# A change to a kernel

A Trainium2 kernel in raw Bass. Each change is traced through the code before it is run; then its result is given, and at the end why.

## The inputs

From the reference program:

~~~python
kernel_name = 'mk_prb_d1_jaxref_r4_e9536c'
_drawn_inputs = setup_inputs
def setup_inputs(seed: int=0):
    np.random.seed(seed)
    _w = jnp.asarray
    def _L0_attn_setup():
        import jax, jax.numpy as jnp
        import numpy as np
        D_MODEL = 256
        N_HEADS = 16
        D_HEAD = D_MODEL // N_HEADS
        B, T = (2, 512)
        EPS = 1e-05
        key = jax.random.key(seed)
        ks = jax.random.split(key, 5)
        s = 1.0 / np.sqrt(D_MODEL)
        return {'x': jax.random.normal(ks[0], (B, T, D_MODEL), dtype=jnp.float32), 'W_q': jax.random.normal(ks[1], (D_MODEL, D_MODEL), dtype=jnp.float32) * s, 'W_k': jax.random.normal(ks[2], (D_MODEL, D_MODEL), dtype=jnp.float32) * s, 'W_v': jax.random.normal(ks[3], (D_MODEL, D_MODEL), dtype=jnp.float32) * s, 'W_o': jax.random.normal(ks[4], (D_MODEL, D_MODEL), dtype=jnp.float32) * s, 'gn_weight': jnp.ones((D_MODEL,), dtype=jnp.float32), 'gn_bias': jnp.zeros((D_MODEL,), dtype=jnp.float32)}
    _L0_attn_in = _L0_attn_setup()
    def _L0_ffn_setup():
        import jax, jax.numpy as jnp
        import numpy as np
        D, H, O, E, TOPK = (256, 1024, 256, 8, 2)
        B, L = (2, 512)
        ROUTE_SCALE = 1.0
        key = jax.random.key(seed)
        ks = jax.random.split(key, 7)
        gb = float(np.sqrt(6.0 / (E + D)))
        return {'x': jax.random.normal(ks[0], (B, L, D), dtype=jnp.float32), 'gate_w': jax.random.uniform(ks[1], (E, D), jnp.float32, -gb, gb), 'gate_b': jnp.zeros((E,), jnp.float32), 'w1': jax.random.normal(ks[2], (E, D, H), jnp.float32) * 0.02, 'b1': jnp.zeros((E, H), jnp.float32), 'w2': jax.random.normal(ks[3], (E, H, O), jnp.float32) * 0.02, 'b2': jnp.zeros((E, O), jnp.float32)}
    _L0_ffn_in = _L0_ffn_setup()
    _d = {'L0_attn_x': _L0_attn_in['x'], 'L0_attn_W_q': _L0_attn_in['W_q'], 'L0_attn_W_k': _L0_attn_in['W_k'], 'L0_attn_W_v': _L0_attn_in['W_v'], 'L0_attn_W_o': _L0_attn_in['W_o'], 'L0_attn_gn_weight': _L0_attn_in['gn_weight'], 'L0_attn_gn_bias': _L0_attn_in['gn_bias'], 'L0_ffn_gate_w': _L0_ffn_in['gate_w'], 'L0_ffn_gate_b': _L0_ffn_in['gate_b'], 'L0_ffn_w1': _L0_ffn_in['w1'], 'L0_ffn_b1': _L0_ffn_in['b1'], 'L0_ffn_w2': _L0_ffn_in['w2'], 'L0_ffn_b2': _L0_ffn_in['b2']}
    _x0 = _d['L0_attn_x']
    _d['L0_attn_x'] = jax.random.normal(jax.random.fold_in(jax.random.key(seed), 1), (4, 1024, 256), dtype=_x0.dtype)
    del _x0
    return _d
def setup_inputs(seed=0):
    import zlib
    import numpy as np
    out = dict(_drawn_inputs(seed))
    spreads = {'L0_attn_gn_weight': (1.0, 0.2),
     'L0_attn_gn_bias': (0.0, 0.1),
     'L0_ffn_gate_b': (0.0, 0.721),
     'L0_ffn_b1': (0.0, 0.474),
     'L0_ffn_b2': (0.0, 0.1)}
    factors = {}
    for name, (base, spread) in spreads.items():
        noise = np.random.default_rng([zlib.crc32(name.encode()), seed]).standard_normal(out[name].shape)
        drawn = base * np.exp(spread * noise) if base else spread * noise
        out[name] = jnp.asarray(drawn.astype(out[name].dtype))
    for name, factor in factors.items():
        out[name] = (out[name] * factor).astype(out[name].dtype)
    return out
~~~

## The kernel

This version passes the check below. Parts that the changes do not touch are left out, as marked.

~~~python
from contextlib import ExitStack
import numpy as np
import concourse.bass as bass
from concourse import mybir
F32 = mybir.dt.float32
FR = mybir.dt.float32r
BF16 = mybir.dt.bfloat16
I32 = mybir.dt.int32
ALU = mybir.AluOpType
ACT = mybir.ActivationFunctionType
AX = mybir.AxisListType.X
P = 128
B, T, D = 4, 1024, 256
KC = D // P
NT = B * T // P
CB = T // P
H, DH = 16, 16
HP = P // DH
HB = 4
NB = H // HB
QH = 2
QR = QH * DH
E, F = 8, 1024
FC = F // P
SLOT = 256
SJ = SLOT // P
# ... lines 27 to 29 left out
GRP = 4
NG = NT // GRP
BIG = 1e30
W = D + 2
PASSES = ((0, 0), (0, 1), (1, 0))
# ... lines 35 to 59 left out
    at, where = 0, {}
# ... lines 61 to 64 left out
def run_steps(eng, first, last, lo, hi, step):
    for i in range(first, lo):
        step(i, i % 2)
    assert lo % 2 == 0 and hi % 2 == 0
    with eng.Fori(lo // 2, hi // 2) as pair:
        step(pair * 2, 0)
        step(pair * 2 + 1, 1)
    for i in range(hi, last):
        step(i, i % 2)
def within(n, count):
    return not isinstance(n, int) or 0 <= n < count
def wait(eng, sem, value):
    if isinstance(value, int) and value <= 0:
        return
    eng.wait_ge(sem, value)
def build(nc, where, x, wq_t, wkv_t, wo_t, gn, gate_t, gate_b, w1, w2, b1, b2, const, out):
# ... lines 81 to 86 left out
    with ExitStack() as ctx:
        def sb(name, shape, dt=F32):
            return ctx.enter_context(nc.sbuf_tensor(name, shape, dt))
        def sem(name):
            return ctx.enter_context(nc.semaphore(name))
        class Arena:
            def __init__(self, name, words, dt):
                self.t, self.words, self.at = sb(name, [P, words], dt), words, 0
            def __call__(self, *dims):
                n = int(np.prod(dims))
                a = self.t[:, self.at:self.at + n]
                self.at += n
                assert self.at <= self.words, (self.at, self.words)
                names = "abcd"[:len(dims)]
                if len(dims) > 1:
                    a = a.rearrange(f"p ({' '.join(names)}) -> p {' '.join(names)}",
                                    **{k: v for k, v in zip(names, dims)})
                return a
        cst = sb("cst", [P, const.shape[1]])
        C = {k: cst[:, a:b] for k, (a, b) in where.items()}
        ident = C["ident"]
        decay = C["decay"].rearrange("p (c i) -> p c i", c=KC)
        xn = sb("xn", [P, NT, D])
        y_t = xn[:].rearrange("p t (c i) -> p t c i", c=KC)
# ... lines 111 to 120 left out
        token_sets = sb("token_sets", [P, 2, P], BF16)
        mask_bf = sb("mask_bf", [P, NT * E], BF16)
# ... lines 123 to 130 stand in the diff
        logit_t = sb("logit_t", [E, 2, GRP * P])
        stats = sb("stats", [P, 2, GRP, 6])
# ... lines 133 to 135 left out
        rt = [ff(NT, E) for _ in range(6)]
        rs = sb("rs", [P, 6, NT])
        slot_expert = sb("slot_expert", [P, NS])
# ... lines 139 to 187 stand in the diff
        sums = ff(NT // 4, 4, D)
        assert NS % 2 == 1
# ... lines 190 to 194 left out
        ps = ctx.enter_context(nc.psum_tensor("ps", [P, 8, 512], F32))
        s = {}
        for name in (
            "consts_in gn_in wq_in wkv_in wo_in small_in w_split_h w_split_l zeroed spare_rows_out "
# ... lines 199 to 206 stand in the diff
            "h_psum h_f h_h h_l ys_psum ys_sum ys_sb pair_slot pairs_out spare out_sb out_done"
        ).split():
# ... lines 209 to 211 left out
        def _(sp):
# ... lines 213 to 244 left out
            sp.wait_ge(s["xt_psum"], 1)
            tokens_stage(2, 0)
            def chunk_step(i, par):
                if within(i + 3, NT):
                    wait(sp, s["xt_psum"], i + 2)
                    tokens_stage(i + 3, 1 - par)
                if within(i + 2, NT):
# ... lines 252 to 263 stand in the diff
                sp.dma_start(w1_raw[par], w1[e].rearrange("a p n -> (a p) n")).then_inc(s[f"w1_in{par}"], 16)
# ... lines 265 to 270 stand in the diff
                             xs_slots[bass.ds(sl, 1)].rearrange("a p d -> (a p) d")).then_inc(s[f"xs_in{par}"], 16)
            def bias_load(sl, par):
                e = expert(sl)
# ... lines 274 to 287 stand in the diff
            sp.wait_ge(s["pairs_out"], 32 * NS)
# ... lines 289 to 294 left out
            sp.wait_ge(s["spare_rows_out"], 16 * NS)
# ... lines 296 to 303 stand in the diff
            for n, dst in enumerate((wq, wkv, wo)):
                pool.wait_ge(s["w_split_h"], n + 1)
                flat = dst[:].rearrange("p s k n -> p s (k n)")
                nc.gpsimd.tensor_tensor(flat[:, 1], w_raw[n], flat[:, 0].bitcast(F32), ALU.subtract).then_inc(s["w_split_l"], 1)
            pool.wait_ge(s["spare_rows_out"], 16 * NS)
            def chunk_scatter(n, par):
                wait(pool, s["fence"], n)
                pool.wait_ge(s[f"rc{par}"], (n - par) * 24 + 48)
                nc.gpsimd.tensor_tensor(fence_out[:, 0:1], eps_col[:], eps_col[:], ALU.add).then_inc(s["fence"], 1)
                for k in range(2):
# ... lines 314 to 340 stand in the diff
                wait(pool, s["fence"], NT + sl)
                nc.gpsimd.tensor_tensor(fence_out[:, 0:1], eps_col[:], eps_col[:], ALU.add).then_inc(s["fence"], 1)
                for j in range(SJ):
# ... lines 344 to 350 stand in the diff
            def ln_std(g, par):
# ... lines 352 to 364 left out
            def step(g, par):
                if within(g + 1, NG):
                    ln_std(g + 1, 1 - par)
                if within(g, NG):
                    ln_copies(g, par)
                if within(g - 1, NG):
                    ln_logit_copy(g - 1, 1 - par)
            def proj_weight_high(n):
                dst, name = ((wq, "wq_in"), (wkv, "wkv_in"), (wo, "wo_in"))[n]
                act.wait_ge(s[name], 16)
                nc.scalar.activation(dst[:].rearrange("p s k n -> p s (k n)")[:, 0], w_raw[n], ACT.Copy).then_inc(s["w_split_h"], 1)
# ... lines 376 to 379 left out
            def w_high(k, sl, par):
                raw, parts_ = ((w1_raw, w1_r), (w2_raw, w2_r))[k]
# ... lines 382 to 444 stand in the diff
                nc.scalar.activation(xs_r[:, 0], ps[:, par, :], ACT.Copy).then_inc(s["xst_h"], 1)
# ... lines 446 to 457 left out
            def slot_step(sl, par):
# ... lines 459 to 465 left out
                hidden_high(sl, FC // 2 - 1)
# ... lines 467 to 478 stand in the diff
            nc.scalar.activation(gn_t[:, 5], gn_t[:, 4], ACT.Sqrt, bias=eps_col[:, 0:1]).then_inc(s["gn_std"], 1)
            run_steps(act, 2, NS, 2, NS - 1, slot_step)
            act.wait_ge(s["gn_ab"], 2)
            act.wait_ge(s["ys_psum"], NS - 1)
            scale = gn_ab[:, 0].rearrange("p b h c -> p (b h) c")
            shift = gn_ab[:, 1].rearrange("p b h c -> p (b h) c")
            def norm_half(hb):
                for c in range(KC):
                    nc.scalar.activation(y_t[:, hb * 4:hb * 4 + 4, c], y_t[:, hb * 4:hb * 4 + 4, c], ACT.Identity,
                                         scale=scale[:, hb:hb + 1, c], bias=shift[:, hb:hb + 1, c]).then_inc(s["yn_f"], 1)
# ... lines 489 to 495 left out
        def _(pe):
            pe.wait_ge(s["consts_in"], 16)
            pe.wait_ge(s["small_in"], 32)
            def parts(out_ap, lhs, rhs, start, stop, **kw):
                for n, (a, b) in enumerate(PASSES):
                    last = pe.matmul(out_ap, lhs(a), rhs(b), start=start and n == 0, stop=stop and n == 2, **kw)
                return last
# ... lines 503 to 528 left out
            for g in range(NG + 2):
# ... lines 530 to 536 stand in the diff
            def key_value_projection(n, par):
                pe.wait_ge(s["xt_h"], n + 1)
                pe.wait_ge(s["xt_l"], n + 1)
                for m, (a, b) in enumerate(PASSES):
                    for k in range(KC):
                        last = pe.matmul(ps[:, 4, :], xt[:, par, a, k * P:(k + 1) * P], wkv[:, b, k, :],
# ... lines 543 to 635 stand in the diff
            pe.wait_ge(s["w_split_l"], 3)
            key_value_projection(0, 0)
            query_projection(0, 0)
# ... lines 639 to 658 stand in the diff
                pe.wait_ge(s["xst_h"], sl + 1)
                pe.wait_ge(s["xst_l"], sl + 1)
                for hp in range(FC // 2):
                    wait(pe, s["h_f"], (sl - 1) * (FC // 2) + hp + 1 if not isinstance(sl, int) or sl else 0)
                    for o in range(2):
                        for m, (a, b) in enumerate(PASSES):
                            for k in range(KC):
                                at = k * F + (2 * hp + o) * P
# ... lines 667 to 670 left out
            def layer2(sl, par):
# ... lines 672 to 674 left out
                for hc in range(FC):
                    if hc % 2 == 0:
                        pe.wait_ge(s["h_l"], sl * (FC // 2) + hc // 2 + 1)
                    for j in range(SJ):
                        at = hc * SLOT + j * P
# ... lines 680 to 682 left out
            def slot_step(sl, par):
                layer1(sl, par)
# ... lines 685 to 694 stand in the diff
            pe.wait_ge(s["ys_sb"], 1)
            pe.matmul(ps[:, 6, 0:2 * B * KC], C["group_mean"], gn_t[:, 0:2].rearrange("p a b c -> p (a b c)"),
# ... lines 697 to 699 left out
            pe.wait_ge(s["xst_l"], NS)
            pe.wait_ge(s["h_f"], NS * (FC // 2))
# ... lines 702 to 714 left out
        def _(dve):
# ... lines 716 to 752 left out
            def chained(ins):
                count[0] += 1
                ins.then_inc(s["dve_route"], 1)
                dve.wait_ge(s["dve_route"], count[0])
# ... lines 757 to 768 left out
            by_expert = rest.rearrange("p t e -> p (t e)").rearrange("p (e t) -> p e t", e=E)
# ... lines 770 to 774 left out
                V.tensor_tensor(shifted, logits[:], over_e(peak), ALU.subtract).then_inc(s["route"], 1)
# ... lines 776 to 783 left out
            def gate_values():
                chained(V.tensor_copy(pair_info[:, :, :, 0], C["token_no"].unsqueeze(2).to_broadcast([P, NT, 2])))
                dve.wait_ge(s["route_exp"], 1)
# ... lines 787 to 789 left out
                for k, onehot in enumerate((first, second)):
                    chained(V.tensor_tensor(tmp, probs, onehot, ALU.mult))
                    chained(V.tensor_reduce(pair_info[:, :, k, 1], tmp, AX, ALU.add))
# ... lines 793 to 799 stand in the diff
                last_t = upto[:, :, NT - 1]
# ... lines 801 to 809 left out
                chained(V.scalar_tensor_tensor(base, base, float(SLOT), before, ALU.mult, ALU.subtract))
# ... lines 811 to 817 stand in the diff
                    chained(V.tensor_reduce(rs[:, 4 + k], tmp, AX, ALU.add))
                    V.tensor_copy(rows2[:, :, k], rs[:, 4 + k]).then_inc(s["rows_done"], 1)
            def experts_of_slots():
# ... lines 821 to 823 left out
                chained(V.tensor_scalar(slot_expert[:], slot_expert[:], float(E - 1), None, ALU.min))
# ... lines 825 to 857 stand in the diff
                dve.wait_ge(s["u_psum"], m + 1)
                dve.wait_ge(s["st_f"], m + 1)
# ... lines 860 to 909 stand in the diff
            second_expert()
# ... lines 911 to 925 stand in the diff
                dve.wait_ge(s["xst_h"], sl + 1)
                wait(dve, s["h_psum"], FC // 2 * sl)
                V.tensor_tensor(xs_r[:, 1], ps[:, par, :], xs_r[:, 0].bitcast(F32), ALU.subtract).then_inc(s["xst_l"], 1)
# ... lines 929 to 943 left out
                V.tensor_copy(pair_slot[:, par], xs[:, par, :, D]).then_inc(s["pair_slot"], 1)
# ... lines 945 to 950 left out
            def slot_step(sl, par):
# ... lines 952 to 955 left out
                for hp in range(FC // 2):
# ... lines 957 to 959 left out
                    V.tensor_tensor(h_r[:, 1, cols], h_f[hp], h_r[:, 0, cols].bitcast(F32), ALU.subtract).then_inc(s["h_l"], 1)
                    if hp == 1:
                        pair_copy(sl, par)
# ... lines 963 to 974 stand in the diff
            gn_count = [0]
# ... lines 976 to 1050 left out
~~~

## The check

Each version is built for the chip and then run in the instruction-level simulator with its race detector on. The run must end, and the outputs must be finite and agree with the reference within bounds. A version can fail by a data race, a semaphore race, a deadlock, NaN or inf, wrong values, a read of memory that it has not written, or a refusal by the build. The simulator fills memory that was never written with NaN and refuses most reads of bytes that still belong to an earlier tile.

## Change 1, to the kernel above

~~~diff
--- before.py
+++ after.py
@@ -123,8 +123,8 @@
         eps_col = sb("eps_col", [P, 1])
         fence_out = sb("fence_out", [P, 1])
         spare_rows = sb("spare_rows", [P, SJ, W])
-        fr = Arena("arena_r", 22016, FR)
-        ff = Arena("arena_f", 12352, F32)
+        fr = Arena("arena_r", 21504, FR)
+        ff = Arena("arena_f", 12864, F32)
         w_raw = [ff(KC * cols) for cols in (D, 2 * D, D)]
         x_grp = ff(2, GRP, D)
         x_grp_t = ff(2, KC, GRP * P)
@@ -139,49 +139,44 @@
         re = sb("re", [P, 6, E])
         rk = sb("rk", [P, E, NK])
         rse = ff(NS, E)
+        after_route = ff.at
         ff.at = 0
         x_chunk = [sb(f"x_chunk{i}", [P, D]) for i in range(2)]
         pair_chunk = [sb(f"pair_chunk{i}", [P, 2, W]) for i in range(2)]
         row_chunk = [sb(f"row_chunk{i}", [P, 2], I32) for i in range(2)]
+        xt = fr(2, 2, KC * P)
+        early = 2 * KC * F + 2 * SJ * W + 2 * (FC + D + SJ)
+        assert ff.at <= after_route
+        ff.at = early
+        s_f = ff(NB, HB * P)
+        assert ff.at <= after_route
+        ff.at = after_route
         kq_f = ff(2, 2 * D)
-        v_f = ff(2, D)
-        s_f = ff(NB, HB * P)
-        y_f = ff(2, D)
+        v_pad = ff(2, H * 2 * DH)
+        kq_t = ff(2, 2, KC * P)
+        q_diag = ff(2, KC, QH * P)
         state_f = ff(KC, P)
         state_t = ff(KC, P)
-        xt = fr(2, 2, KC * P)
-        v_wide = fr(2, NB, HB * P)
-        diag_at = fr.at
-        q_diag = fr(2, 2, KC, QH * P)
-        fr.at = diag_at + 2 * KC * F
-        kq_t = fr(2, 2, 2, KC * P)
-        k_r = fr(2, 2, D)
-        fr.at = diag_at + 4 * KC * F
-        s_r = fr(2, 2, NB, HB * P)
-        state_r = fr(2, KC * P)
-        def v_part(par, part, g0=0, groups=NB):
-            return bass.AP(v_wide.tensor, v_wide[:, par, g0, part * DH:part * DH + 1].offset,
-                           [list(v_wide.ap[0]), [HB * P, groups], [P + 2 * DH, HB], [1, DH]])
+        def v_own(par, c=None):
+            pairs = H // QH if c is None else HP // QH
+            return bass.AP(v_pad.tensor, v_pad[:, par, (c or 0) * HP * 2 * DH:(c or 0) * HP * 2 * DH + 1].offset,
+                           [list(v_pad.ap[0]), [QH * 2 * DH, pairs], [3 * DH, QH], [1, DH]])
         y_stats = sb("y_stats", [P, KC, NT, 6])
-        after_f = ff.at
+        ff.at = 0
+        w1_raw, w2_raw = [ff(KC * F)], [ff(FC * D)]
         xs = ff(2, SJ, W)
         b1_slot = ff(2, FC)
         b2_slot = ff(2, D)
         gate_slot = ff(2, SJ)
-        raw_at = ff.at
-        w1_raw, w2_raw = [ff(KC * F), None], [ff(FC * D), None]
-        w2_raw[1] = ff(FC * D)
-        pair_slot = sb("pair_slot", [P, 2, SJ], I32)
-        ff.at = 0
-        w1_raw[1] = ff(KC * F)
+        assert ff.at == early
+        w1_raw.append(ff(KC * F))
+        w2_raw.append(ff(FC * D))
         h_f = [ff(2 * SLOT), ff(2 * SLOT)] + [pair_chunk[i][:].rearrange("p k w -> p (k w)")[:, 0:2 * SLOT] for i in range(2)]
         ys = ff(SJ * D)
-        assert ff.at <= after_f
+        pair_slot = sb("pair_slot", [P, 2, SJ], I32)
         fr.at = 0
         xs_r = fr(2, KC * SLOT)
         h_r = fr(2, FC * SLOT)
-        assert fr.at <= diag_at
-        fr.at = diag_at
         w1_r, w2_r = [fr(2, KC * F), None], [fr(2, FC * D), None]
         w1_r[1], w2_r[1] = fr(2, KC * F), fr(2, FC * D)
         ff.at = 0
@@ -199,8 +194,8 @@
             "x_in0 x_in1 x_in2 x_in3 x_in4 x_in5 x_in6 x_in7 "
             "ln_stats ln_var ln_std ln_rstd ln_xg ln_t_psum ln_t_sb ln_logit_psum ln_logit_t ln_back_psum ln_logit ln_xn "
             "route dve_route route_exp route_mask route_psum rows_done route_done tables_done "
-            "xc0 xc1 rc0 rc1 xt_psum xt_h xt_l kv_psum q_psum k_f k_h k_l v_f v_h v_l q_f kqt_psum kqt_h kqt_l q_diag "
-            "s_psum s_f s_h s_l_pool s_l_dve y_psum across_done u_psum st_t st_f st_h st_l y_f yt_psum y_t y_stats "
+            "xc0 xc1 rc0 rc1 xt_psum xt_h xt_l kv_psum q_psum k_f q_f v kt_psum qt_psum k_t q_t q_diag "
+            "s_psum s_f y_psum across_done u_psum st_t st_f y_t y_stats "
             "fence scat0 scat1 r_zero "
             "gn_chain gn_avg_psum gn_var gn_std gn_ab yn_f yn_h yn_l o_psum sums_x sums_in0 sums_in1 sums_in2 sums_in3 sums_in4 sums_in5 sums_in6 sums_in7 "
             "xs_in0 xs_in1 bias_in0 bias_in1 w1_in0 w1_in1 w2_in0 w2_in1 w1_h w1_l w2_h w2_l xst_psum xst_h xst_l "
@@ -252,12 +247,9 @@
                     wait(sp, s[f"scat{par}"], (i - par) * 16 + 32)
                     pairs_stage(i + 2, par)
             run_steps(sp, 0, NT, 4, 28, chunk_step)
-            sp.wait_ge(s["route_done"], 1)
-            for par in range(2):
-                sp.wait_ge(s[f"scat{par}"], 16 * NT)
             def expert(sl):
                 return bass.ds(sp.value_load(expert_of[0:1, bass.ds(sl, 1)], min_val=0, max_val=E - 1), 1)
-            def slot_load(sl, par):
+            def weights_load(sl, par):
                 e = expert(sl)
                 wait(sp, s["w1_h"], sl - 1)
                 wait(sp, s["w1_l"], sl - 1)
@@ -265,6 +257,7 @@
                 wait(sp, s["w2_h"], sl - 1)
                 wait(sp, s["w2_l"], sl - 1)
                 sp.dma_start(w2_raw[par], w2[e].rearrange("a p n -> (a p) n")).then_inc(s[f"w2_in{par}"], 16)
+            def rows_load(sl, par):
                 wait(sp, s["xst_psum"], sl - 1)
                 wait(sp, s["pair_slot"], sl - 1)
                 sp.dma_start(xs[:, par].rearrange("p j d -> p (j d)"),
@@ -274,14 +267,19 @@
                 wait(sp, s["ys_sb"], sl - 1)
                 sp.dma_start(b1_slot[:, par], b1[e].rearrange("a p n -> (a p) n")).then_inc(s[f"bias_in{par}"], 16)
                 sp.dma_start(b2_slot[:, par], b2[e].to_broadcast([P, D])).then_inc(s[f"bias_in{par}"], 16)
-            slot_load(0, 0)
+            sp.wait_ge(s["route_done"], 1)
+            weights_load(0, 0)
+            for par in range(2):
+                sp.wait_ge(s[f"scat{par}"], 16 * NT)
+            rows_load(0, 0)
             bias_load(0, 0)
-            sp.wait_ge(s["s_l_pool"], NB // 2 * NT)
-            sp.wait_ge(s["s_l_dve"], NB // 2 * NT)
-            slot_load(1, 1)
+            sp.wait_ge(s["y_psum"], NT)
+            weights_load(1, 1)
+            rows_load(1, 1)
             def slot_step(sl, par):
                 if within(sl + 2, NS):
-                    slot_load(sl + 2, par)
+                    weights_load(sl + 2, par)
+                    rows_load(sl + 2, par)
                 if within(sl + 1, NS):
                     bias_load(sl + 1, 1 - par)
             run_steps(sp, 0, NS, 2, NS - 3, slot_step)
@@ -296,8 +294,7 @@
         @block.gpsimd
         def _(pool):
             nc.gpsimd.memset(spare_rows[:], 0.0).then_inc(s["zeroed"], 1)
-            nc.gpsimd.memset(state_r.bitcast(F32), 0.0).then_inc(s["r_zero"], 1)
-            nc.gpsimd.memset(v_wide.bitcast(F32), 0.0).then_inc(s["r_zero"], 1)
+            nc.gpsimd.memset(v_pad, 0.0).then_inc(s["r_zero"], 1)
             pool.wait_ge(s["consts_in"], 16)
             pool.wait_ge(s["zeroed"], 1)
             nc.gpsimd.tensor_copy(spare_rows[:, :, D:D + 1], C["spare_no"].unsqueeze(2)).then_inc(s["spare"], 1)
@@ -314,27 +311,7 @@
                     nc.gpsimd.indirect_dma_start(
                         xs_rows, bass.IndirectOffsetOnAxis(ap=row_chunk[par][:, k:k + 1], axis=0),
                         pair_chunk[par][:, k, :], None).then_inc(s[f"scat{par}"], 16)
-            def score_low(i, par, g):
-                pool.wait_ge(s["s_h"], NB * i + g + 1)
-                wait(pool, s["y_psum"], i - 1)
-                nc.gpsimd.tensor_tensor(s_r[:, par, 1, g], s_f[:, g],
-                                        s_r[:, par, 0, g].bitcast(F32), ALU.subtract).then_inc(s["s_l_pool"], 1)
-            def step(i, par):
-                n, np_ = i + 1, 1 - par
-                if within(i, NT):
-                    score_low(i, par, 0)
-                if within(i, NT):
-                    score_low(i, par, 2)
-                if within(i - 1, NT):
-                    pool.wait_ge(s["st_h"], i)
-                    nc.gpsimd.tensor_tensor(state_r[:, 1], state_f.rearrange("p c i -> p (c i)"),
-                                            state_r[:, 0].bitcast(F32), ALU.subtract).then_inc(s["st_l"], 1)
-                if within(i + 2, NT):
-                    chunk_scatter(i + 2, par)
-                if within(n, NT):
-                    pool.wait_ge(s["k_h"], n + 1)
-                    nc.gpsimd.tensor_tensor(k_r[:, np_, 1], kq_f[:, np_, 0:D], k_r[:, np_, 0].bitcast(F32), ALU.subtract).then_inc(s["k_l"], 1)
-            run_steps(pool, -2, NT, 4, 28, step)
+            run_steps(pool, 0, NT, 4, 28, chunk_scatter)
             def rows_scatter(sl, par):
                 pool.wait_ge(s["ys_sb"], sl + 1)
                 pool.wait_ge(s["sums_x"], 16)
@@ -344,7 +321,6 @@
                     nc.gpsimd.indirect_dma_start(
                         sum_rows, bass.IndirectOffsetOnAxis(ap=pair_slot[:, par, j:j + 1], axis=0),
                         ys[:, j * D:(j + 1) * D], None, compute_op=ALU.add).then_inc(s["pairs_out"], 16)
-            step(NT, NT % 2)
             run_steps(pool, 0, NS, 2, NS - 1, rows_scatter)
         @block.scalar
         def _(act):
@@ -382,63 +358,56 @@
                 act.wait_ge(s[f"w{k + 1}_in{par}"], (sl - par) * 8 + 16)
                 wait(act, s["ys_psum"] if k else s["h_psum"], sl - 1 if k else FC // 2 * (sl - 1))
                 nc.scalar.activation(parts_[par][:, 0], raw[par], ACT.Copy).then_inc(s[f"w{k + 1}_h"], 1)
-            def score_high(i, par, g):
-                act.wait_ge(s["s_f"], NB * i + g + 1)
-                wait(act, s["y_psum"], i - 1)
-                nc.scalar.activation(s_r[:, par, 0, g], s_f[:, g], ACT.Copy).then_inc(s["s_h"], 1)
+            def tokens_high(n, par):
+                act.wait_ge(s["xt_psum"], n + 1)
+                wait(act, s["kv_psum"], n - 1)
+                wait(act, s["q_psum"], n - 1)
+                nc.scalar.activation(xt[:, par, 0], ps[:, 4, 0:D], ACT.Copy).then_inc(s["xt_h"], 1)
+            def values(n, par):
+                act.wait_ge(s["k_f"], n + 1)
+                wait(act, s["u_psum"], n - 1)
+                wait(act, s["y_psum"], n - 1)
+                nc.scalar.activation(v_own(par), ps[:, 4, D:2 * D].rearrange("p (g o d) -> p g o d", o=QH, d=DH), ACT.Copy).then_inc(s["v"], 1)
+            def keys_back(n, par):
+                act.wait_ge(s["kt_psum"], n + 1)
+                wait(act, s["s_psum"], NB * (n - 1))
+                nc.scalar.activation(kq_t[:, par, 0], ps[:, 6, 0:D], ACT.Copy).then_inc(s["k_t"], 1)
+            def queries_back(n, par):
+                act.wait_ge(s["qt_psum"], n + 1)
+                wait(act, s["across_done"], n - 1)
+                nc.scalar.activation(kq_t[:, par, 1], ps[:, 5, D:2 * D], ACT.Copy).then_inc(s["q_t"], 1)
+            def diagonal_queries(n, par):
+                act.wait_ge(s["qt_psum"], n + 1)
+                wait(act, s["s_psum"], NB * (n - 1))
+                for o in range(QH):
+                    nc.scalar.activation(q_diag[:, par, :, o * P:(o + 1) * P], ps[:, 5, D:2 * D].rearrange("p (c i) -> p c i", c=KC),
+                                         ACT.Copy, scale=C["own_head"][:, o:o + 1]).then_inc(s["q_diag"], 1)
+            def output_back(n, par):
+                act.wait_ge(s["y_psum"], n + 1)
+                act.wait_ge(s[f"rc{par}"], (n - par) * 24 + 48)
+                nc.scalar.activation(y_t[:, bass.ds(n, 1)].rearrange("p a c i -> p (a c i)"), ps[:, 7, 0:D], ACT.Copy).then_inc(s["y_t"], 1)
             def chunk(i, par):
-                n, np_ = i + 1, 1 - par
+                if within(i - 1, NT):
+                    output_back(i - 1, 1 - par)
                 if within(i, NT):
-                    score_high(i, par, 0)
-                if within(n, NT):
-                    act.wait_ge(s["kqt_psum"], n + 1)
-                    wait(act, s["across_done"], n - 1)
-                    nc.scalar.activation(kq_t[:, np_, :, 0], ps[:, 5, :].rearrange("p (w n) -> p w n", w=2), ACT.Copy).then_inc(s["kqt_h"], 1)
+                    queries_back(i, par)
+                if within(i + 1, NT):
+                    values(i + 1, 1 - par)
+                if within(i + 1, NT):
+                    keys_back(i + 1, 1 - par)
+                if within(i + 1, NT):
+                    diagonal_queries(i + 1, 1 - par)
                 if within(i + 2, NT):
-                    m = i + 2
-                    act.wait_ge(s["xt_psum"], m + 1)
-                    wait(act, s["q_psum"], m - 1)
-                    nc.scalar.activation(xt[:, par, 0], ps[:, 4, 0:256], ACT.Copy).then_inc(s["xt_h"], 1)
-                if isinstance(i, int) and i == -2:
-                    act.wait_ge(s["r_zero"], 2)
-                    act.wait_ge(s["route"], 1)
-                    nc.scalar.activation(rt[2], rt[1], ACT.Exp).then_inc(s["route_exp"], 1)
-                if within(i, NT):
-                    score_high(i, par, 1)
-                if within(i, NT):
-                    score_high(i, par, 2)
-                if within(n, NT):
-                    act.wait_ge(s["kqt_l"], n + 1)
-                    wait(act, s["s_psum"], NB * (n - 1))
-                    for o in range(QH):
-                        nc.scalar.activation(q_diag[:, np_, :, :, o * P:(o + 1) * P], kq_t[:, np_, 1].rearrange("p s (c i) -> p s c i", c=KC),
-                                             ACT.Copy, scale=C["own_head"][:, o:o + 1]).then_inc(s["q_diag"], 1)
-                if within(i - 1, NT):
-                    act.wait_ge(s["st_f"], i + 1)
-                    act.wait_ge(s["across_done"], i)
-                    nc.scalar.activation(state_r[:, 0], state_f.rearrange("p c i -> p (c i)"), ACT.Copy).then_inc(s["st_h"], 1)
-                if within(i, NT):
-                    score_high(i, par, 3)
-                if isinstance(i, int) and i == NT - 1:
-                    w_high(0, 0, 0)
-                if within(i - 2, NT):
-                    m = i - 2
-                    act.wait_ge(s["yt_psum"], m + 1)
-                    nc.scalar.activation(y_t[:, bass.ds(m, 1)].rearrange("p a c i -> p (a c i)"), ps[:, 6, 0:256], ACT.Copy).then_inc(s["y_t"], 1)
-                if within(n, NT):
-                    act.wait_ge(s["v_f"], n + 1)
-                    wait(act, s["y_psum"], n - 1)
-                    nc.scalar.activation(v_part(np_, 0), v_f[:, np_].rearrange("p (g h d) -> p g h d", g=NB, h=HB), ACT.Copy).then_inc(s["v_h"], 1)
-                if within(n, NT):
-                    act.wait_ge(s["k_f"], n + 1)
-                    wait(act, s["u_psum"], n - 1)
-                    nc.scalar.activation(k_r[:, np_, 0], kq_f[:, np_, 0:D], ACT.Copy).then_inc(s["k_h"], 1)
-                if within(i + 2, NT):
-                    m = i + 2
-                    act.wait_ge(s["k_f"], m + 1)
-                    wait(act, s["v_l"], m - 1)
-                    nc.scalar.activation(v_f[:, par], ps[:, 4, D:2 * D], ACT.Copy).then_inc(s["v_f"], 1)
-            run_steps(act, -2, NT, 4, 28, chunk)
+                    tokens_high(i + 2, par)
+            chunk(-2, 0)
+            act.wait_ge(s["route"], 1)
+            nc.scalar.activation(rt[2], rt[1], ACT.Exp).then_inc(s["route_exp"], 1)
+            act.wait_ge(s["r_zero"], 1)
+            chunk(-1, 1)
+            run_steps(act, 0, NT, 4, 28, chunk)
+            w_high(0, 0, 0)
+            w_high(1, 0, 0)
+            chunk(NT, NT % 2)
             def xs_high(sl, par):
                 act.wait_ge(s["xst_psum"], sl + 1)
                 wait(act, s["h_psum"], FC // 2 * sl)
@@ -467,12 +436,7 @@
                 if within(sl + 1, NS):
                     xs_high(sl + 1, 1 - par)
                     w_high(1, sl + 1, 1 - par)
-            act.wait_ge(s["across_done"], NT)
-            w_high(1, 0, 0)
             xs_high(0, 0)
-            chunk(NT, NT % 2)
-            chunk(NT + 1, 1 - NT % 2)
-            act.wait_ge(s["st_l"], NT)
             slot_step(0, 0)
             slot_step(1, 1)
             act.wait_ge(s["gn_var"], 1)
@@ -530,7 +494,7 @@
                 ln_step(g, g % 2)
             def x_transposes(n, par):
                 pe.wait_ge(s[f"xc{par}"], (n - par) * 8 + 16)
-                wait(pe, s["v_f"], n)
+                wait(pe, s["v"], n)
                 for k in range(KC):
                     last = pe.transpose(ps[:, 4, k * P:(k + 1) * P], x_chunk[par][:, k * P:(k + 1) * P], ident)
                 last.then_inc(s["xt_psum"], 1)
@@ -543,93 +507,95 @@
                                          start=(m == 0 and k == 0), stop=(m == 2 and k == KC - 1))
                 last.then_inc(s["kv_psum"], 1)
             def query_projection(n, par):
-                wait(pe, s["kqt_h"], n)
-                wait(pe, s["kqt_l"], n)
+                pe.wait_ge(s["xt_h"], n + 1)
+                pe.wait_ge(s["xt_l"], n + 1)
+                wait(pe, s["q_t"], n)
+                wait(pe, s["q_diag"], QH * n)
                 for m, (a, b) in enumerate(PASSES):
                     for k in range(KC):
                         last = pe.matmul(ps[:, 5, 0:D], xt[:, par, a, k * P:(k + 1) * P], wq[:, b, k, :],
                                          start=(m == 0 and k == 0), stop=(m == 2 and k == KC - 1))
                 last.then_inc(s["q_psum"], 1)
-            def kq_transposes(n, par):
+            def slot_transposes(sl, par):
+                pe.wait_ge(s[f"xs_in{par}"], (sl - par) * 8 + 16)
+                wait(pe, s["xst_h"], sl - 1)
+                wait(pe, s["xst_l"], sl - 1)
+                for k in range(KC):
+                    for j in range(SJ):
+                        last = pe.transpose(ps[:, par, (k * SJ + j) * P:(k * SJ + j + 1) * P], xs[:, par, j, k * P:(k + 1) * P], ident)
+                last.then_inc(s["xst_psum"], 1)
+            def key_transposes(n, par):
                 pe.wait_ge(s["k_f"], n + 1)
+                wait(pe, s["st_t"], min(n, NT - 1) if isinstance(n, int) else n)
+                for c in range(KC):
+                    last = pe.transpose(ps[:, 6, c * P:(c + 1) * P], kq_f[:, par, c * P:(c + 1) * P], ident)
+                last.then_inc(s["kt_psum"], 1)
+            def query_transposes(n, par):
                 pe.wait_ge(s["q_f"], n + 1)
-                for c in range(2 * KC):
-                    last = pe.transpose(ps[:, 5, c * P:(c + 1) * P], kq_f[:, par, c * P:(c + 1) * P], ident)
-                last.then_inc(s["kqt_psum"], 1)
+                for c in range(KC):
+                    last = pe.transpose(ps[:, 5, (KC + c) * P:(KC + c + 1) * P], kq_f[:, par, (KC + c) * P:(KC + c + 1) * P], ident)
+                last.then_inc(s["qt_psum"], 1)
             def scores(n, par):
-                pe.wait_ge(s["kqt_h"], n + 1)
-                pe.wait_ge(s["kqt_l"], n + 1)
+                pe.wait_ge(s["k_t"], n + 1)
                 pe.wait_ge(s["q_diag"], QH * (n + 1))
                 for c in range(KC):
-                    for m, (a, b) in enumerate(PASSES):
-                        for g in range(NB):
-                            rows = slice(g * QR, (g + 1) * QR)
-                            if c == 0 and m == 0:
-                                wait(pe, s["s_f"], NB * (n - 1) + g + 1 if not isinstance(n, int) or n > 0 else 0)
-                            last = pe.matmul(ps[:, g, c * QH * P:(c + 1) * QH * P], kq_t[rows, par, 0, a, c * P:(c + 1) * P],
-                                             q_diag[rows, par, b, c], start=(m == 0), stop=(m == 2))
-                            if c == KC - 1 and m == 2:
-                                last.then_inc(s["s_psum"], 1)
+                    for g in range(NB):
+                        rows = slice(g * QR, (g + 1) * QR)
+                        if c == 0:
+                            wait(pe, s["s_f"], NB * (n - 1) + g + 1 if not isinstance(n, int) or n > 0 else 0)
+                        last = pe.matmul(ps[:, g, c * QH * P:(c + 1) * QH * P], kq_t[rows, par, 0, c * P:(c + 1) * P],
+                                         q_diag[rows, par, c], start=True, stop=True)
+                        if c == KC - 1:
+                            last.then_inc(s["s_psum"], 1)
             def across(n, par):
-                wait(pe, s["st_h"], n)
-                wait(pe, s["st_l"], n)
-                wait(pe, s["y_f"], n)
-                y_bank = ps[:, 7, :].rearrange("p (h s d) -> p h s d", h=H, s=2)
+                pe.wait_ge(s["st_f"], n + 1)
+                pe.wait_ge(s["q_t"], n + 1)
+                wait(pe, s["y_t"], n)
                 for c in range(KC):
-                    heads = y_bank[:, c * HP:(c + 1) * HP]
-                    both = state_r[:, :, c * P:(c + 1) * P].rearrange("p s (h d) -> p h s d", h=HP)
-                    pe.matmul(heads, kq_t[:, par, 1, 0, c * P:(c + 1) * P], both, start=(c == 0), stop=False, skip_group_check=True)
-                    last = pe.matmul(heads[:, :, 0], kq_t[:, par, 1, 1, c * P:(c + 1) * P], state_r[:, 0, c * P:(c + 1) * P],
-                                     start=False, stop=False, skip_group_check=True)
+                    last = pe.matmul(ps[:, 7, c * P:(c + 1) * P], state_f[:, c], kq_t[:, par, 1, c * P:(c + 1) * P],
+                                     start=(c == 0), stop=False, skip_group_check=True)
                 last.then_inc(s["across_done"], 1)
             def inside(n, par):
-                pe.wait_ge(s["s_h"], NB * (n + 1))
-                pe.wait_ge(s["s_l_pool"], 2 * (n + 1))
-                pe.wait_ge(s["s_l_dve"], 2 * (n + 1))
-                for h in range(H):
-                    g, col = h % HP // QH, (h // HP * QH + h % QH) * P
-                    for a in range(2):
-                        last = pe.matmul(ps[:, 7, h // HB * P:(h // HB + 1) * P],
-                                         s_r[:, par, a, g, col:col + P],
-                                         v_wide[:, par, h // HB, h % HB * P:(h % HB + 1) * P], start=False,
-                                         stop=(h == H - 1 and a == 1), skip_group_check=True)
+                pe.wait_ge(s["s_f"], NB * (n + 1))
+                pe.wait_ge(s["v"], n + 1)
+                for c in range(KC):
+                    for o in range(QH):
+                        for g in range(NB):
+                            h = c * HP + g * QH + o
+                            last = pe.matmul(ps[g * QR:(g + 1) * QR, 7, c * P:(c + 1) * P], v_pad[:, par, h * 2 * DH:(h + 1) * 2 * DH],
+                                             s_f[:, g, (c * QH + o) * P:(c * QH + o + 1) * P], start=False,
+                                             stop=(c == KC - 1 and o == QH - 1), skip_group_check=True)
                 last.then_inc(s["y_psum"], 1)
             def state_sums(n, par):
-                pe.wait_ge(s["k_h"], n + 1)
-                pe.wait_ge(s["k_l"], n + 1)
-                pe.wait_ge(s["v_h"], n + 1)
-                pe.wait_ge(s["v_l"], n + 1)
-                wait(pe, s["y_t"], n - 1)
+                pe.wait_ge(s["k_f"], n + 1)
+                pe.wait_ge(s["v"], n + 1)
+                pe.wait_ge(s["k_t"], min(n + 2, NT) if isinstance(n, int) else n + 2)
                 for c in range(KC):
-                    last = parts(ps[:, 6, 256 + c * P:256 + (c + 1) * P], lambda a: k_r[:, par, a, c * P:(c + 1) * P],
-                                 lambda b: v_part(par, b, c * HP // HB, HP // HB), c == 0, c == KC - 1, skip_group_check=True)
+                    last = pe.matmul(ps[:, 6, 256 + c * P:256 + (c + 1) * P], kq_f[:, par, c * P:(c + 1) * P], v_own(par, c),
+                                     start=(c == 0), stop=(c == KC - 1), skip_group_check=True)
                 last.then_inc(s["u_psum"], 1)
-            def y_transposes(n, par):
-                pe.wait_ge(s["y_f"], n + 1)
-                wait(pe, s["y_t"], n)
-                pe.wait_ge(s["st_t"], min(n + 2, NT) if isinstance(n, int) else n + 2)
-                for c in range(KC):
-                    last = pe.transpose(ps[:, 6, c * P:(c + 1) * P], y_f[:, par, c * P:(c + 1) * P], ident)
-                last.then_inc(s["yt_psum"], 1)
             def chunk(i, par):
+                if within(i + 1, NT):
+                    query_projection(i + 1, 1 - par)
+                if within(i + 1, NT):
+                    key_transposes(i + 1, 1 - par)
                 if within(i, NT):
-                    scores(i, par)
-                if within(i - 1, NT):
-                    state_sums(i - 1, 1 - par)
-                if within(i + 1, NT):
-                    kq_transposes(i + 1, 1 - par)
+                    across(i, par)
                 if within(i + 2, NT):
                     x_transposes(i + 2, par)
-                if within(i - 1, NT):
-                    inside(i - 1, 1 - par)
+                if within(i + 1, NT):
+                    query_transposes(i + 1, 1 - par)
+                if within(i, NT - 1):
+                    state_sums(i, par)
+                if isinstance(i, int) and i == NT - 1:
+                    pe.wait_ge(s["s_f"], NT * NB)
+                    slot_transposes(0, 0)
+                if within(i, NT):
+                    inside(i, par)
+                if within(i + 1, NT):
+                    scores(i + 1, 1 - par)
                 if within(i + 2, NT):
                     key_value_projection(i + 2, par)
-                if within(i + 2, NT):
-                    query_projection(i + 2, par)
-                if within(i - 2, NT):
-                    y_transposes(i - 2, par)
-                if within(i, NT):
-                    across(i, par)
             pe.wait_ge(s["ln_logit"], NG)
             x_transposes(0, 0)
             pe.wait_ge(s["w_split_h"], 3)
@@ -639,20 +605,15 @@
             pe.wait_ge(s["route_mask"], 1)
             pe.wait_ge(s["tables_done"], 3)
             for k in range(2):
-                last = pe.matmul(ps[:, 6 + k, 0:NT * E], token_sets[:, k], mask_bf[:], start=True, stop=True)
+                last = pe.matmul(ps[:, 1 + k, 0:NT * E], token_sets[:, k], mask_bf[:], start=True, stop=True)
             last.then_inc(s["route_psum"], 1)
-            chunk(-1, 1)
+            key_transposes(0, 0)
+            x_transposes(1, 1)
+            query_transposes(0, 0)
             pe.wait_ge(s["rows_done"], 2)
-            pe.wait_ge(s["r_zero"], 2)
+            scores(0, 0)
+            key_value_projection(1, 1)
             run_steps(pe, 0, NT, 4, 28, chunk)
-            def slot_transposes(sl, par):
-                pe.wait_ge(s[f"xs_in{par}"], (sl - par) * 8 + 16)
-                wait(pe, s["xst_h"], sl - 1)
-                wait(pe, s["xst_l"], sl - 1)
-                for k in range(KC):
-                    for j in range(SJ):
-                        last = pe.transpose(ps[:, par, (k * SJ + j) * P:(k * SJ + j + 1) * P], xs[:, par, j, k * P:(k + 1) * P], ident)
-                last.then_inc(s["xst_psum"], 1)
             def layer1(sl, par):
                 pe.wait_ge(s["w1_h"], sl + 1)
                 pe.wait_ge(s["w1_l"], sl + 1)
@@ -685,10 +646,6 @@
                 if within(sl + 1, NS):
                     slot_transposes(sl + 1, 1 - par)
                 layer2(sl, par)
-            pe.wait_ge(s["s_f"], NT * NB)
-            slot_transposes(0, 0)
-            chunk(NT, NT % 2)
-            chunk(NT + 1, 1 - NT % 2)
             slot_step(0, 0)
             slot_step(1, 1)
             pe.wait_ge(s["gn_chain"], 4)
@@ -793,7 +750,7 @@
             def slots_of_experts():
                 dve.wait_ge(s["route_psum"], 1)
                 dve.wait_ge(s["route_exp"], 1)
-                chained(V.tensor_copy(by_expert, ps[:, 6, 0:NT * E].rearrange("p (t e) -> p e t", t=NT)))
+                chained(V.tensor_copy(by_expert, ps[:, 1, 0:NT * E].rearrange("p (t e) -> p e t", t=NT)))
                 chained(V.memset(tmp, 1.0))
                 chained(V.tensor_tensor_scan(upto.rearrange("p e t -> p (e t)"), tmp.rearrange("p t e -> p (t e)"),
                                              by_expert.rearrange("p e t -> p (e t)"), 0.0, ALU.mult, ALU.add))
@@ -811,7 +768,7 @@
             def rows_of_tokens():
                 chained(V.tensor_tensor(upto, upto, by_expert, ALU.subtract))
                 chained(V.tensor_tensor(upto, upto, base.unsqueeze(2).to_broadcast([P, E, NT]), ALU.add))
-                chained(V.tensor_tensor(rest, ps[:, 7, 0:NT * E].rearrange("p (t e) -> p t e", t=NT),
+                chained(V.tensor_tensor(rest, ps[:, 2, 0:NT * E].rearrange("p (t e) -> p t e", t=NT),
                                         upto.rearrange("p e t -> p t e"), ALU.add))
                 for k, onehot in enumerate((first, second)):
                     chained(V.tensor_tensor(tmp, rest, onehot, ALU.mult))
@@ -825,33 +782,21 @@
                 V.tensor_copy(expert_of[:], slot_expert[:]).then_inc(s["route_done"], 1)
             def tokens_low(m, par):
                 dve.wait_ge(s["xt_h"], m + 1)
+                wait(dve, s["kv_psum"], m - 1)
                 wait(dve, s["q_psum"], m - 1)
                 V.tensor_tensor(xt[:, par, 1], ps[:, 4, 0:256], xt[:, par, 0].bitcast(F32), ALU.subtract).then_inc(s["xt_l"], 1)
             def keys(m, par):
                 dve.wait_ge(s["kv_psum"], m + 1)
-                wait(dve, s["k_l"], m - 1)
-                wait(dve, s["kqt_psum"], m - 1)
+                wait(dve, s["u_psum"], m - 1)
+                wait(dve, s["kt_psum"], m - 1)
                 V.tensor_tensor(kq_f[:, par, 0:D], ps[:, 4, 0:D], C["tab_k"], ALU.mult).then_inc(s["k_f"], 1)
             def queries(m, par):
                 dve.wait_ge(s["q_psum"], m + 1)
+                wait(dve, s["qt_psum"], m - 1)
                 V.tensor_tensor(kq_f[:, par, D:2 * D], ps[:, 5, 0:D], C["tab_q"], ALU.mult).then_inc(s["q_f"], 1)
-            def transposed_low(n, par):
-                dve.wait_ge(s["kqt_h"], n + 1)
-                wait(dve, s["across_done"], n - 1)
-                V.tensor_tensor(kq_t[:, par, :, 1], ps[:, 5, :].rearrange("p (w n) -> p w n", w=2),
-                                kq_t[:, par, :, 0].bitcast(F32), ALU.subtract).then_inc(s["kqt_l"], 1)
-            def values_low(n, par):
-                dve.wait_ge(s["v_h"], n + 1)
-                V.tensor_tensor(v_part(par, 1), v_f[:, par].rearrange("p (g h d) -> p g h d", g=NB, h=HB),
-                                v_part(par, 0).bitcast(F32), ALU.subtract).then_inc(s["v_l"], 1)
-            def score_low(i, par, g):
-                dve.wait_ge(s["s_h"], NB * i + g + 1)
-                wait(dve, s["y_psum"], i - 1)
-                V.tensor_tensor(s_r[:, par, 1, g], s_f[:, g], s_r[:, par, 0, g].bitcast(F32), ALU.subtract).then_inc(s["s_l_dve"], 1)
             def masked_scores(i, g):
                 dve.wait_ge(s["s_psum"], NB * i + g + 1)
-                low = s["s_l_pool"] if g % 2 == 0 else s["s_l_dve"]
-                wait(dve, low, 2 * (i - 1) + g // 2 + 1 if not isinstance(i, int) or i > 0 else 0)
+                wait(dve, s["y_psum"], i)
                 V.tensor_tensor(s_f[:, g].rearrange("p (h i) -> p h i", h=HB), ps[:, g, :].rearrange("p (h i) -> p h i", h=HB),
                                 C["causal"].unsqueeze(1).to_broadcast([P, HB, P]), ALU.mult).then_inc(s["s_f"], 1)
             def state_sum(m):
@@ -860,50 +805,34 @@
                 V.tensor_tensor(state_t, ps[:, 6, 256:512].rearrange("p (c i) -> p c i", c=KC), state_f, ALU.add).then_inc(s["st_t"], 1)
             def new_state(m):
                 dve.wait_ge(s["st_t"], m + 1)
-                wait(dve, s["st_h"], m)
-                wait(dve, s["st_l"], m)
+                dve.wait_ge(s["across_done"], m + 1)
                 V.scalar_tensor_tensor(state_f, state_t, C["keep"][:, bass.ds(m + 1, 1)], decay, ALU.mult, ALU.mult).then_inc(s["st_f"], 1)
             def output_stats(m):
                 dve.wait_ge(s["y_t"], m + 1)
                 for c in range(KC):
                     V.bn_stats(y_stats[:, c, bass.ds(m, 1)].rearrange("p a k -> p (a k)"),
                                y_t[:, bass.ds(m, 1), c].rearrange("p a i -> p (a i)")).then_inc(s["y_stats"], 1)
-            def output_sum(m, par):
-                dve.wait_ge(s["y_psum"], m + 1)
-                wait(dve, s["yt_psum"], m - 1)
-                V.tensor_reduce(y_f[:, par].rearrange("p (h d) -> p h d", h=H),
-                                ps[:, 7, :].rearrange("p (h s d) -> p h d s", h=H, s=2), AX, ALU.add).then_inc(s["y_f"], 1)
             def chunk(i, par):
+                if within(i - 2, NT):
+                    output_stats(i - 2)
+                if within(i - 1, NT - 1):
+                    state_sum(i - 1)
+                if within(i + 1, NT):
+                    tokens_low(i + 1, 1 - par)
+                if within(i - 1, NT - 1):
+                    new_state(i - 1)
                 if within(i, NT):
                     masked_scores(i, 0)
                 if within(i, NT):
                     masked_scores(i, 1)
-                if within(i - 1, NT):
-                    state_sum(i - 1)
+                if within(i + 1, NT):
+                    keys(i + 1, 1 - par)
                 if within(i, NT):
                     masked_scores(i, 2)
                 if within(i + 1, NT):
-                    transposed_low(i + 1, 1 - par)
-                if within(i - 1, NT):
-                    new_state(i - 1)
-                if within(i + 2, NT):
-                    tokens_low(i + 2, par)
+                    queries(i + 1, 1 - par)
                 if within(i, NT):
                     masked_scores(i, 3)
-                if within(i - 3, NT):
-                    output_stats(i - 3)
-                if within(i - 1, NT):
-                    output_sum(i - 1, 1 - par)
-                if within(i + 2, NT):
-                    keys(i + 2, par)
-                if within(i, NT):
-                    score_low(i, par, 1)
-                if within(i, NT):
-                    score_low(i, par, 3)
-                if within(i + 2, NT):
-                    queries(i + 2, par)
-                if within(i + 1, NT):
-                    values_low(i + 1, 1 - par)
             shifted_logits()
             tokens_low(0, 0)
             first_expert()
@@ -911,15 +840,9 @@
             keys(0, 0)
             queries(0, 0)
             slots_of_experts()
-            transposed_low(0, 0)
             gate_values()
-            tokens_low(1, 1)
             rows_of_tokens()
-            values_low(0, 0)
-            keys(1, 1)
-            queries(1, 1)
             experts_of_slots()
-            dve.wait_ge(s["ln_xn"], NG)
             V.memset(state_f, 0.0).then_inc(s["st_f"], 1)
             run_steps(dve, 0, NT, 4, 28, chunk)
             def xs_low(sl, par):
@@ -963,12 +886,10 @@
                 if within(sl + 1, NS):
                     xs_low(sl + 1, 1 - par)
                     w2_low(sl + 1, 1 - par)
+            chunk(NT, NT % 2)
+            chunk(NT + 1, 1 - NT % 2)
             w1_low(0, 0)
             xs_low(0, 0)
-            chunk(NT, NT % 2)
-            chunk(NT + 1, 1 - NT % 2)
-            chunk(NT + 2, NT % 2)
-            dve.wait_ge(s["u_psum"], NT)
             w2_low(0, 0)
             slot_step(0, 0)
             slot_step(1, 1)
~~~

### Trace

1. The diff, in order.
- Arenas: `fr` 22016 to 21504 words, `ff` 12352 to 12864.
- Layout: `after_route`, `early`; `s_f` at `early`; `kq_f`, `v_pad`, `kq_t`, `q_diag`, `state_f`, `state_t` after routing; `v_wide`, `k_r`, `s_r`, `state_r`, `v_f`, `y_f` removed; slot buffers moved.
- Semaphores: low-part and `kqt` names removed; `v`, `kt_psum`, `qt_psum`, `k_t`, `q_t` added.
- SP: `slot_load` split into `weights_load` and `rows_load`; slot 1 waits for `y_psum`.
- Pool: one memset of `v_pad`; only `chunk_scatter` in the loop.
- ACT: new copies out of banks 4, 5, 6, 7; chunk order rewritten.
- PE: split key and query transposes (banks 6 and 5), transposed output in bank 7, single fp32 matmuls, `state_sums` one chunk earlier, route sums in banks 1 and 2.
- DVE: low parts and `output_sum` removed; `tokens_low`, `keys`, `queries` one chunk later; tail reordered; `ln_xn` wait dropped.

2. Layout. `early` = 4096 + 1032 + 532 = 5660, and the slot buffers placed from 0 reach w1 2048, w2 2048, xs 1032, b1 16, b2 512, gate 4 = 5660, so `assert ff.at == early` holds. `s_f` takes 5660..7708. From `after_route` the attention buffers take 4 × 1024 + 2 × 256 = 4608 words, so `after_route` may be at most 8256. The printed pieces before it are w_raw 2048, x_grp 2048, x_grp_t 2048, rt 1536 and `ff(NS, E)`. NS and lines 133 to 135 are left out, so the total is not closed. The total of both arenas is unchanged at 34368 words. In `fr`, 1024 + 4096 + 4 × 4096 = 21504, which fits exactly.

3. Do the new overlaps race? `w1_raw[1]` covers `s_f`, and `w2_raw[1]` starts at 7708 and reaches into the area of `kq_f`. `sp.wait_ge(s["y_psum"], NT)` stands before `weights_load(1, 1)`. That increment sits on the last `inside` matmul, behind the reads of `s_f`, `kq_f` and `v_pad` on PE. The Trainium skill's tensor engine page says matmuls start and complete in program order. This closes. `xs_r` covers `xt`; its first write waits for `xst_psum`, which comes after the last projection on PE. This closes too.

4. Is `v_pad` correct? `v_own` addresses pair·64 + o·48 + d, which is (2·pair + o)·32 + o·16 + d. `inside` takes `h * 2 * DH` with h = c·8 + g·2 + o, so the value sits in half o and the other half is zero from the Pool memset. ACT waits `r_zero` ≥ 1 before `chunk(-1, 1)`, where `values(0)` first writes. The output partitions g·32 + o·16 match head 2g + o. The values close.

5. Bank 7: `across` has `start=(c == 0)` over all four quadrants, then c = 1 finds its bits clear and overwrites. `inside` adds with `start=False`. Between them PE writes banks 4, 5, 6 and, once, 0. The ACT reader `output_back` is ordered by `y_psum`, and the next `across` waits `y_t` ≥ n. Closed.

6. Bank 4: `x_transposes(n)` waits `v` ≥ n, and `values` waits `k_f`, so both readers are finished. Bank 5: `query_projection(n)` waits `q_t` ≥ n and `q_diag` ≥ 2n, covering the ACT reads, and `q_f` was already awaited by `query_transposes(n - 1)`. No collision shows in either.

7. Prologue by hand. PE does `key_transposes(0, 0)`: `k_f` ≥ 1 is met by `keys(0, 0)`, and the `st_t` wait has value min(0, 31) = 0, which `wait` skips. `x_transposes(1, 1)` needs `v` ≥ 1, from ACT `chunk(-1, 1)`. `query_transposes(0, 0)` needs `q_f` ≥ 1, present. `scores(0, 0)` needs `k_t` ≥ 1 and `q_diag` ≥ 2, both from ACT `chunk(-1, 1)`. Its `rows_done` ≥ 2 guard follows the DVE routing reads of banks 1 and 2. `key_value_projection(1, 1)` needs `xt_h` ≥ 2 from the end of that ACT chunk, and `xt_l` ≥ 2 from `tokens_low(1)` in DVE chunk 0. All of this runs.

8. PE `chunk(0, 0)` starts with `query_projection(1, 1)`. It needs `q_t` ≥ 1, which ACT chunk 0 gives through `queries_back(0)`, and `q_diag` ≥ 2, present. It runs.
Next is `key_transposes(1, 1)`: `pe.wait_ge(s["k_f"], n + 1)` asks 2. DVE chunk 0 runs `keys(1)` after `kv_psum` = 2; its `masked_scores(0, 0)` and `(0, 1)` only need `s_psum` 1 and 2. Met.
Then `wait(pe, s["st_t"], min(n, NT - 1) if isinstance(n, int) else n)` asks min(1, 31) = 1, a positive value that `wait` does issue.

9. Who raises `st_t` to 1? The printed increment is in `state_sum(m)`, `.then_inc(s["st_t"], 1)`, behind `dve.wait_ge(s["u_psum"], m + 1)`. For m = 0 that asks `u_psum` ≥ 1. The memset of `state_f` raises `st_f`, not `st_t`. `u_psum` is raised by `last.then_inc(s["u_psum"], 1)` in PE `state_sums(n)`. Was `state_sums(0)` called before? The prologue has none. In `chunk(0, 0)` it stands after `key_transposes(1)`, `across(0)`, `x_transposes(2)` and `query_transposes(1)`. PE is therefore held at a wait whose release needs an instruction later in its own stream.

10. Could the PE reorder window let it past? The skill says only LDWEIGHTS is pulled ahead while matmuls stay in program order, and the semaphore wait stands in the PE stream itself. Moreover, `state_sums(0)` waits `k_t` ≥ min(2, 32) = 2, which is `keys_back(1)`, which needs `kt_psum` ≥ 2, the increment of the blocked `key_transposes(1)`. The cycle has a second edge, so order alone would not open it. A middle trip, i = 10, has the same form: `key_transposes(11)` asks `st_t` ≥ 11, `state_sum(10)` needs `u_psum` ≥ 11, and `state_sums(10)` comes later in that chunk.

11. The other engines at that point: DVE passes `queries(1)` (`q_psum` = 2) and `masked_scores(0, 3)`, then stops in chunk 1 at `state_sum(0)`. ACT chunk 0 passes `values(1)` and stops in `keys_back(1)` on `kt_psum` ≥ 2. SP stops for lack of further `xt_psum`. None of them can raise `st_t`.

12. Remaining places. `w_high(1, 0, 0)` before `chunk(NT, ...)` depends only on `w2_in0`, which SP sends after its staging; no cycle of its own. `output_back` waits `rc{par}`, covering the pair staging out of `xn`. The dropped `ln_xn` wait guarded an old `state_f` place that lay over the norm buffers; the new one lies past `after_route`.

13. Weighing. The arena total is the only open point ahead of the run, and the printed sizes leave room. The wait in `key_transposes(1)` is met on every schedule and has no reachable increment, with PE, DVE and ACT all blocked behind it. No earlier race was found. The forecast is a deadlock in the first attention chunk.

Verdict before the run: it deadlocks (chance of passing: 4 in 100).

### Result

The version deadlocked.

~~~text
DeadlockException: Deadlock detected!
simulate(): machine quiescent with 13 timeline(s) still parked — deadlock:
  Core 0: PE waits for DVE, DVE waits for PE.
  The program has branches, so an instruction said to be still to come may never run.
  Core 0: PE is stuck at I-1595 (Matmult, kernel.py:531): st_t (Sem160) is 0 and must be >= 1. DVE I-3428 (TensorTensor, kernel.py:805) would add 1, but comes 1 instruction after I-3427, where DVE is stuck; 8 more instructions would add to it.
  Core 0: DVE is stuck at I-3427 (EventSemaphore, just before kernel.py:805): u_psum (Sem159) is 0 and must be >= 1. PE I-1612 (Matmult, kernel.py:574) would add 1, but comes 12 instructions after I-1595, where PE is stuck; 8 more instructions would add to it.
  Core 0: ACT is stuck at I-867 (Activation, kernel.py:374): kt_psum (Sem150) is 1 and must be >= 2. PE I-1596 (Matmult, kernel.py:531) would add 1,
~~~

## Trying a fix

Step 9 found this: PE holds in `key_transposes(1)` with `st_t` 0 against 1, and DVE with `u_psum` 0 against 1. Bank 6 needs only the preceding sum, `state_sums(n - 2)`, to be read, hence `st_t` at least `n - 1`. ACT's cut `kt_psum` line follows.

~~~diff
--- before.py
+++ after.py
@@ -527,5 +527,5 @@
             def key_transposes(n, par):
                 pe.wait_ge(s["k_f"], n + 1)
-                wait(pe, s["st_t"], min(n, NT - 1) if isinstance(n, int) else n)
+                wait(pe, s["st_t"], n - 1)
                 for c in range(KC):
                     last = pe.transpose(ps[:, 6, c * P:(c + 1) * P], kq_f[:, par, c * P:(c + 1) * P], ident)
~~~

In chunk i the wait now asks `st_t` for i, given by `state_sum(i - 1)` after the previous chunk's `state_sums(i - 1)`. Bank 6 stays guarded, since `state_sums(i - 1)` also waited for `keys_back(i)`. The last request is 30 of 31 increments. The chunk cycle closes on PE, ACT and DVE when recounted. The risk is a hidden fault in the slot stage or left-out lines, which have not run yet. Chance of passing: 79 in 100.

The patched version passed the check.

The run confirms that the wait for `n - 1` cures the deadlock and that the whole kernel then ends with correct outputs in the simulator; the patched version was not run on a chip. It gives up no part of the change and keeps the guard of bank 6. The other waits that the change reordered passed along with it, but no run tested any of them alone.

## Why change 1 failed

The deciding rule comes from code and message: an in-order stream cannot wait for what only its own later instruction enables. Before the change, `y_transposes(i - 2)` asked for at most i sums in chunk i, not for i + 1 as `key_transposes(i + 1)` does in change 1, and `state_sums(i - 1)` stood earlier in that chunk, so the count was already due.

A chip would hang too (not run): the waits are in the program, and the tensor engine page lets only LDWEIGHTS move ahead.

The trace in hindsight. Steps 8 to 10 decided it, the second edge through `k_t` ≥ 2 included. Step 11 matches the stops printed for DVE and ACT. Step 2 left the arena total open and rested on left-out lines; the simulation ran, so the build accepted the layout. Step 12's claim that `rc{par}` covers "the pair staging out of `xn`" also rests on left-out lines, so step 13 was wrong to call the arena total the only open point. The deadlock came too early to test the later overlaps; the patched version, which differs in this wait alone, shows that the simulator accepts them.

To carry over. When a reordering moves a producer relative to a wait on the same engine, and the awaited count rises only through that producer's results, count the increments that the producer calls before the wait can lead to: the wait value may not exceed them. It must still be high enough that, together with the other waits, every read of the buffer that the next write would disturb is finished.
